# A change to a kernel

A Trainium2 kernel in Tile. Each change is traced through the code before it is run; then its result is given, and at the end why.

## The inputs

From the reference program:

~~~python
kernel_name = 'mk_conv_preact_d2_conv_nchw256_c8e142'
def setup_inputs(seed: int = 0):
    np.random.seed(seed)
    _w = jnp.asarray
    def _rec_inputs():
        import jax
        import jax.numpy as jnp
        _gk = jax.random.key(seed)
        x = -0.0003482 + 1 * jax.random.normal(jax.random.fold_in(_gk, 1), (8, 256, 96, 96), jnp.float32)
        return x
    x = _rec_inputs()
    def _L0_conv_setup():
        import jax, jax.numpy as jnp
        import numpy as np
        NUM_HEADS = 8
        EPS = 1e-12
        def pconv(x, w, b=None):
            y = jnp.einsum('bchw,oc->bohw', x, w)
            if b is not None:
                y = y + b[None, :, None, None]
            return y
        def l2_normalize_lastdim(z):
            n = jnp.sqrt(jnp.sum(jnp.real(z * jnp.conj(z)), axis=-1, keepdims=True))
            return z / jnp.maximum(n, EPS)
        key = jax.random.key(seed)
        ks = jax.random.split(key, 9)
        b, c, h, w = (8, 256, 96, 96)
        scale = 0.02
        x = jax.random.normal(ks[0], (b, c, h, w), dtype=jnp.float32)
        w1 = jax.random.normal(ks[1], (c, c), dtype=jnp.float32) * scale
        b1 = jax.random.normal(ks[2], (c,), dtype=jnp.float32) * scale
        w2 = jax.random.normal(ks[3], (c, c), dtype=jnp.float32) * scale
        b2 = jax.random.normal(ks[4], (c,), dtype=jnp.float32) * scale
        w3 = jax.random.normal(ks[5], (c, c), dtype=jnp.float32) * scale
        b3 = jax.random.normal(ks[6], (c,), dtype=jnp.float32) * scale
        w_out = jax.random.normal(ks[7], (c, c), dtype=jnp.float32) * scale
        temperature = jnp.ones((NUM_HEADS, 1, 1), dtype=jnp.float32)
        return {'x': x, 'w1': w1, 'b1': b1, 'w2': w2, 'b2': b2, 'w3': w3, 'b3': b3, 'w_out': w_out, 'temperature': temperature}
    _L0_conv_all = _L0_conv_setup()
    _L0_conv_in = {k: v for k, v in _L0_conv_all.items() if k in ('w1', 'b1', 'w2', 'b2', 'w3', 'b3', 'w_out', 'temperature', )}
    del _L0_conv_all
    def _L1_conv_setup():
        import jax, jax.numpy as jnp
        import numpy as np
        EPS = 1e-06
        key = jax.random.key(seed)
        ks = jax.random.split(key, 7)
        B, C, H, W = (8, 256, 128, 128)
        ratio = 8
        d = C // ratio
        x = jax.random.normal(ks[0], (B, C, H, W), dtype=jnp.float32)
        Wq = jax.random.normal(ks[1], (d, C), dtype=jnp.float32) * 0.05
        bq = jax.random.normal(ks[2], (d,), dtype=jnp.float32) * 0.05
        Wk = jax.random.normal(ks[3], (d, C), dtype=jnp.float32) * 0.05
        bk = jax.random.normal(ks[4], (d,), dtype=jnp.float32) * 0.05
        Wv = jax.random.normal(ks[5], (C, C), dtype=jnp.float32) * 0.05
        bv = jax.random.normal(ks[6], (C,), dtype=jnp.float32) * 0.05
        return {'x': x, 'Wq': Wq, 'bq': bq, 'Wk': Wk, 'bk': bk, 'Wv': Wv, 'bv': bv}
    _L1_conv_all = _L1_conv_setup()
    _L1_conv_in = {k: v for k, v in _L1_conv_all.items() if k in ('Wq', 'bq', 'Wk', 'bk', 'Wv', 'bv', )}
    del _L1_conv_all
    return {
        "x": x,
        "L0_conv_w1": _L0_conv_in["w1"],
        "L0_conv_b1": _L0_conv_in["b1"],
        "L0_conv_w2": _L0_conv_in["w2"],
        "L0_conv_b2": _L0_conv_in["b2"],
        "L0_conv_w3": _L0_conv_in["w3"],
        "L0_conv_b3": _L0_conv_in["b3"],
        "L0_conv_w_out": _L0_conv_in["w_out"],
        "L0_conv_temperature": _L0_conv_in["temperature"],
        "L1_conv_Wq": _L1_conv_in["Wq"],
        "L1_conv_bq": _L1_conv_in["bq"],
        "L1_conv_Wk": _L1_conv_in["Wk"],
        "L1_conv_bk": _L1_conv_in["bk"],
        "L1_conv_Wv": _L1_conv_in["Wv"],
        "L1_conv_bv": _L1_conv_in["bv"],
    }
~~~

## The kernel

This version passes the check below. Parts that the changes do not touch are left out, as marked.

~~~python
from contextlib import ExitStack
from math import pi, sin
import concourse.bass as bass
import concourse.tile as tile
from concourse import mybir
from concourse.masks import make_identity
from concourse._compat import with_exitstack
F32 = mybir.dt.float32
AF = mybir.ActivationFunctionType
ALU = mybir.AluOpType
AX = mybir.AxisListType
P = 128
KC = 2
HEAD = 32
D = 32
ROWS = 8
TR = 4
G = 4
NB8 = 8
NZ = 33
NH = 8
GN_EPS = 1e-5
NORM_EPS = 1e-12
KSUM_EPS = 1e-6
@with_exitstack
def two_layer_kernel(ctx: ExitStack, tc: tile.TileContext, x, w1t, b1, w2t, b2, w3, b3, wot, temp,
                     wqt, bq, wkt, bk, wvt, bv, gavg, gmat, tmat, out):
    nc = tc.nc
    B, C, H, W = x.shape
    HW = H * W
    NT = H // ROWS
    TW = ROWS * W
    CH = 384
    PR = CH // W
    NC = HW // CH
    NB = 4
    NS = NC // NB
    HB = W // 2
    AW = HW + 16
    LO = AW - 2 * NS * CH
    NG = H // 2 // G
    NQ = W // 32
    assert C == KC * P and H == W and TW == 2 * CH and NT == 2 * NS and NC == 2 * NT and W <= P and NG % 2 == 0 and TR == G
    assert C == 32 * NB8 and W == 32 * NQ and PR * W == CH and HB % PR == 0 and NG * 2 * G == H
    const = ctx.enter_context(tc.tile_pool(name="const", bufs=1))
    one = ctx.enter_context(tc.tile_pool(name="one", bufs=1))
    two = ctx.enter_context(tc.tile_pool(name="two", bufs=2))
    four = ctx.enter_context(tc.tile_pool(name="four", bufs=4))
    ring = ctx.enter_context(tc.tile_pool(name="ring", bufs=5))
    psum = ctx.enter_context(tc.tile_pool(name="psum", bufs=5, space=bass.MemoryType.PSUM))
    dram = ctx.enter_context(tc.tile_pool(name="dram", bufs=1, space=bass.MemoryType.DRAM))
    pacc = ctx.enter_context(tc.tile_pool(name="pacc", bufs=3, space=bass.MemoryType.PSUM))
    x_v = x.rearrange("b (k p) h w -> b p k (h w)", p=P)
    out_v = out.rearrange("b (k p) h w -> b p k (h w)", p=P)
    arenas = [const.tile([P, KC, AW], F32, name=f"arena{i}") for i in range(2)]
    def x_of(b):
        return arenas[b % 2]
    def y_of(b):
        return arenas[1 - b % 2]
    def acc_tile(name):
        return pacc.tile([P, 512], F32, tag="acc", name=name)
    def ring_tile(name):
        return ring.tile([P, 2 * NQ * (C + 2)], F32, tag="ring", name=name)
    def ps_tile(name):
        return psum.tile([P, 512], F32, tag="ps", name=name)
    def load_x(b, t):
        nc.sync.dma_start(out=x_of(b)[:, :, t * TW:(t + 1) * TW], in_=x_v[b, :, :, t * TW:(t + 1) * TW])
    SG = NB8 * 2 * W
    TO = 2 * SG + 4
    def staged(b, v, at=0):
        return x_of(b)[:, v % 2, at * SG:at * SG + SG + at]
    def turned(b):
        return [x_of(b)[:, c, TO:TO + 2 * NQ * C].rearrange("p (q r n) -> p q r n", q=NQ, r=2) for c in range(2)]
    def load_grouped(b, v):
        xs = x[b].rearrange("(c i) h w -> i c h w", i=32)
        if 2 * v == NG:
            m = H // 2
            f, g = (staged(b, v, i)[:, 0:C].rearrange("p (c w) -> p c w", c=NB8) for i in range(2))
            for q in range(NQ):
                s = slice(32 * q, 32 * q + 32)
                n = 32 if q else 31
                o = W + 1 - 32 * (q + 1)
# ... lines 83 to 86 left out
        for a in range(G):
            h, s = 2 * (G * v + a), slice(32 * a, 32 * a + 32)
            nc.sync.dma_start(out=f[s], in_=xs[:, :, h:h + 2].rearrange("p c r w -> p c (r w)"))
            if h:
# ... lines 91 to 96 left out
    ident = const.tile([P, P], F32, name="ident")
    make_identity(nc, ident)
    ones = const.tile([P, P], F32, name="ones")
    nc.vector.memset(ones, 1.0)
    mask4 = const.tile([P, D + 4], F32, name="mask4")
    nc.vector.memset(mask4, 0.0)
    gsel = const.tile([P, NZ, 4], F32, name="gsel")
    nc.vector.memset(gsel, 0.0)
    esel = const.tile([P, 4], F32, name="esel")
    nc.vector.memset(esel, 0.0)
    for j in range(4):
        s = slice(32 * j, 32 * j + 32)
        nc.vector.memset(mask4[s, 4 + j:5 + j], 1.0)
        nc.vector.memset(mask4[s, 12 + j:D + 4:4], 1.0)
        nc.vector.memset(esel[s, j:j + 1], 1.0 / HEAD)
    rep4 = const.tile([P, P], F32, name="rep4")
    sel8 = const.tile([P, 8 * D], F32, name="sel8")
    NX = 4
    WI = 15
    xT = const.tile([P, NX, 2, C + 2], F32, name="xT")
    gavg_sb = const.tile([P, P], F32, name="gavg_sb")
    gri = setup[:, 6 * W:6 * W + 2 * P]
    pw = const.tile([P, 1], F32, name="pw")
    nc.vector.memset(pw, 1.0)
    nc.vector.memset(pw[0:32], 0.5 ** 0.5)
    hw2 = const.tile([P, 1], F32, name="hw2")
    nc.vector.memset(hw2, -2.0 * HW)
    for m in range(KC):
        nc.vector.memset(hw2[32 * m:32 * m + 1], 2.0 * HW)
    epsb = const.tile([P, 1], F32, name="epsb")
    nc.vector.memset(epsb, GN_EPS)
    wo = const.tile([P, KC, C], F32, name="wo")
    wo_v = wot.rearrange("(n q) o -> q n o", q=HEAD)
    wkq0 = const.tile([P, KC, 2, D], F32, name="wkq0")
    b12 = const.tile([P, 2, P], F32, name="b12")
    b3col = const.tile([P, KC], F32, name="b3col")
    bkq4 = const.tile([P, 2], F32, name="bkq4")
    tcol = const.tile([P, KC], F32, name="tcol")
    def load_small():
        nc.gpsimd.memset(b12[0:64], 0.0)
        yield
        for c, v in enumerate((b1, b2)):
            for m in range(KC):
                nc.sync.dma_start(out=b12[32 * m:32 * m + 1, c, :], in_=v[m * P:(m + 1) * P].unsqueeze(0))
        yield
        for c, v in enumerate((bk, bq)):
            nc.sync.dma_start(out=bkq4[:, c:c + 1], in_=bass.AP(v.tensor, v.offset, [[0, 4], [1, 32], [1, 1]]))
        for k in range(KC):
            nc.sync.dma_start(out=tcol[:, k:k + 1], in_=bass.AP(temp.tensor, temp.offset + 4 * k, [[1, 4], [0, HEAD], [1, 1]]))
        yield
        for c, v in enumerate((wkt, wqt)):
            nc.sync.dma_start(out=wkq0[:, :, c, :], in_=v.rearrange("(k p) o -> p k o", p=P))
        nc.sync.dma_start(out=b3col, in_=b3.rearrange("(k p) -> p k", p=P))
        yield
        nc.sync.dma_start(out=wo[:, 0, :], in_=bass.AP(wot.tensor, wot.offset, [[C, 16], [HEAD * C, NH], [1, C]]))
        for j in range(16):
            nc.sync.dma_start(out=wo[NH * j:NH * j + NH, 1, :], in_=wo_v[HEAD - j if j else 16])
            if j % 4 == 3:
                yield
    csn = const.tile([P, 3, H], F32, name="csn")
    N = H // 2
# ... lines 158 to 163 left out
    rt = dram.tile([H, 2 * W], F32, name="rt")
    NP = NG
    RW = TR * (W + 2) + P - W
    rx = dram.tile([NP + 1, W, RW], F32, name="rx")
    xtd = dram.tile([2, NG // 2, P, 2 * NQ * C], F32, name="xtd")
    xtm = dram.tile([W, C], F32, name="xtm")
    def tables():
        pcs = ps_tile("pcs")
        for c in range(2):
            nc.tensor.matmul(pcs[0:H, c:c + 1], lhsT=csn[0:1, c, :], rhs=ones[0:1, 0:1], start=True, stop=True)
# ... lines 174 to 186 left out
        v = rt[0:N + 1, 1:]
        nc.sync.dma_start(out=rows[:, :, 1:W + 1], in_=bass.AP(v.tensor, v.offset, [[1, W], [2 * W, N + 1], [1, W]]))
        nc.scalar.copy(rows[:, :, 0:1], csn[0:W, 2, 0:N + 1].unsqueeze(2))
        nc.scalar.mul(rows[:, :, W + 1:W + 2], csn[0:W, 2, 0:N + 1].unsqueeze(2), -1.0)
        nc.scalar.copy(big[:, (N + 1) * (W + 2):], csn[0:W, 2, 0:P - W])
        yield
        for q in range(NQ):
            s = slice(32 * q, 32 * q + 32)
            v = big[s, 0:NP * TR * (W + 2)]
            src = bass.AP(v.tensor, v.offset, [list(v.ap[0]), [TR * (W + 2), NP], [1, RW]])
            nc.sync.dma_start(out=rx[0:NP].rearrange("i (j q) w -> q j i w", q=NQ)[q], in_=src)
        nc.sync.dma_start(out=rx[NP][:, 0:P + 2], in_=big[:, N * (W + 2):N * (W + 2) + P + 2])
# ... lines 199 to 201 left out
        for j in range(4):
# ... lines 203 to 205 left out
            nc.vector.tensor_copy(gsel[:, 32, j:j + 1], gri[:, o + 16:o + 17])
        nc.vector.reduce_sum(rep4[:, 0:D], ident.rearrange("p (j d) -> p d j", d=D), axis=AX.X)
        for j in range(1, 4):
            nc.vector.tensor_copy(rep4[:, 32 * j:32 * j + 32], rep4[:, 0:D])
        nc.vector.tensor_copy(sel8.rearrange("p (i d) -> p i d", d=D), rep4[:, 0:8].unsqueeze(2).to_broadcast([P, 8, D]))
        nc.vector.tensor_scalar_mul(csn[:, 0:2, N + 1:H], csn[:, 0:2, N + 1:H], -1.0)
        yield from load_small()
    def tm_tile(name):
        return four.tile([P, 2 * (C + 2)], F32, tag="tm", name=name)[0:W, 0:RW]
    def stats_chunk(st, b, c, k):
        nc.vector.bn_stats(out=st[:, k, c, :], in_=x_of(b)[:, k, c * CH:(c + 1) * CH])
    def new_stats(name):
        return one.tile([P, KC, NC, 6], F32, tag="st", name=name)
    def aggregate(mv, st, k):
        nc.vector.bn_aggr(out=mv[:, k, :], in_=st[:, k, :, :].rearrange("p n s -> p (n s)"))
    def group_norm(mv, name, first=2):
        yield first
        pm = ps_tile(f"gm_{name}")
        nc.tensor.matmul(pm[:, 0:KC], lhsT=gavg_sb, rhs=mv[:, :, 0], start=True, stop=True)
        pv = ps_tile(f"gv_{name}")
        nc.tensor.matmul(pv[:, 0:KC], lhsT=gavg_sb, rhs=mv[:, :, 1], start=True, stop=False)
        dm = two.tile([P, KC], F32, tag="dm", name=f"dm_{name}")
        nc.vector.tensor_sub(dm, mv[:, :, 0], pm[:, 0:KC])
        dv = two.tile([P, KC], F32, tag="dv", name=f"dv_{name}")
        nc.scalar.activation(dv, dm, AF.Square)
        nmean = two.tile([P, KC], F32, tag="nmean", name=f"nmean_{name}")
        nc.vector.tensor_scalar_mul(nmean, pm[:, 0:KC], -1.0)
        yield 1
        nc.tensor.matmul(pv[:, 0:KC], lhsT=gavg_sb, rhs=dv, start=False, stop=True)
        sd = two.tile([P, KC], F32, tag="sd", name=f"sd_{name}")
        nc.scalar.activation(sd, pv[:, 0:KC], AF.Sqrt, bias=epsb)
        rstd = two.tile([P, KC], F32, tag="rstd", name=f"rstd_{name}")
        nc.vector.reciprocal(rstd, sd)
        return nmean, rstd, dm
    s0 = {}
    R2 = 0.5 ** 0.5
    def finish(stage):
        for _ in stage:
            pass
    held = {}
    def release(key):
        if next(held.get(key, iter(())), None) is None:
            held.pop(key, None)
# ... lines 249 to 252 left out
    def place(u):
        own, k, o = places[u]
        return (x_of(0) if own else y_of(0))[0:W, k, o:o + 2 * N2]
    def first_loads():
        nc.sync.dma_start(out=t0[:, 0:2 * W], in_=tmat[0, :, W:3 * W])
        x0 = x_of(0)
        def load(lo, hi):
            nc.sync.dma_start(out=x0[:, :, lo * W:hi * W], in_=x_v[0, :, :, lo * W:hi * W])
        for lo, hi in ((0, 4), (H - 4, H), (4, 8), (H - 8, H - 4), (8, 16), (H - 16, H - 8)):
            load(lo, hi)
        yield
        load(16, 24)
        yield
        for lo in (H - 24, 24, H - 32):
            load(lo, lo + 8)
        yield
        for t in range(4, NT // 2):
# ... lines 270 to 272 left out
    def first_sums():
        b = 0
        x0 = x_of(0)
        acc = [acc_tile(f"acc{c}_{b}") for c in range(2)]
        CB = C + 2
        NU = H // 4
        eos, gs = {}, {}
        xr = x0[:, :, 0:HW].rearrange("p k (h w) -> p k h w", w=W)
        def mirrored(u):
            nr = 2 if u < NU else 1
            g = two.tile([P, CH], F32, tag="v16", name=f"g_{b}_{u}")[:, 0:KC * nr * W].rearrange("p (k r w) -> p k r w", k=KC, r=nr)
            h = H - 2 * u
            parts = [(g, xr[:, :, h:h - nr:-1])] if u else [(g[:, :, r:r + 1], xr[:, :, (H - r) % H:(H - r) % H + 1]) for r in range(nr)]
            for to, v in parts:
                nc.scalar.copy(to[:, :, :, 1:W], v[:, :, :, W - 1:0:-1])
                nc.scalar.copy(to[:, :, :, 0:1], v[:, :, :, 0:1])
            return g
        def turn(u):
# ... lines 291 to 295 left out
            for c in range(2):
                pt = ps_tile(f"x_{b}_{u}_{c}")
                for r in range(nr):
                    for k in range(KC):
                        v = g[:, k, r, :] if c else xr[:, k, 2 * u + r, :]
                        nc.tensor.transpose(pt[0:W, r * C + k * P:r * C + (k + 1) * P], v, ident)
                copy = nc.vector.tensor_copy if c else nc.scalar.copy
                copy(t[:, c * N2:c * N2 + nr * C], pt[0:W, 0:nr * C])
        def pair(u):
            nr = 2 if u < NU else 1
            eo = ring_tile(f"eo_{b}_{u}")[0:W, 0:2 * nr * CB].rearrange("p (q c n) -> p q c n", q=nr, c=2)
            f, g = (place(u)[:, c * N2:c * N2 + nr * C].rearrange("p (r n) -> p r n", r=nr) for c in range(2))
            e, o = (eo[:, :, c, 1:C + 1] for c in range(2))
            nc.gpsimd.memset(eo[:, :, :, 0:CB:CB - 1], 1.0 if u < NU else R2)
            if u in (0, NU):
                nc.gpsimd.memset(eo[:, 0, :, 0:CB:CB - 1], R2)
                nc.vector.tensor_scalar_mul(o[:, 0], g[:, 0], R2)
                nc.vector.scalar_tensor_tensor(e[:, 0], in0=f[:, 0], scalar=R2, in1=o[:, 0], op0=ALU.mult, op1=ALU.add)
                nc.vector.scalar_tensor_tensor(o[:, 0], in0=f[:, 0], scalar=R2, in1=o[:, 0], op0=ALU.mult, op1=ALU.subtract)
                e, o, f, g = (v[:, 1:] for v in (e, o, f, g))
            if u < NU:
                nc.gpsimd.tensor_add(e, f, g)
                nc.vector.tensor_sub(o, f, g)
            eos[u] = eo
        gs[0] = mirrored(0)
        turn(0)
        turn(1)
        pair(0)
        yield
        for u in range(NU + 1):
            if u + 2 <= NU:
                turn(u + 2)
            if u < NU:
                pair(u + 1)
            eo = eos.pop(u)
            for q in range(2 if u < NU else 1):
                products(acc, eo, q, W, u == 0 and q == 0, u == NU)
            yield
        s0[b] = acc, weights(b)
    def weights(b):
        wl = ring_tile(f"wl_{b}")[:, 0:6 * C].rearrange("p (k o) -> p k o", k=KC)
        for o, v in enumerate((w1t, w2t, w3)):
            nc.sync.dma_start(out=wl[:, :, o * C:(o + 1) * C], in_=v.rearrange("(k p) o -> p k o", p=P))
        return wl
    def products(acc, eo, q, np_, first, last):
        for c in range(2):
            for m in range(KC):
                nc.tensor.matmul(acc[c][:, m * (C + 1):m * (C + 1) + C + 1 - m * P],
                                 lhsT=eo[0:np_, q, c, 1 + m * P:1 + (m + 1) * P],
                                 rhs=eo[0:np_, q, c, m * (P + 1):C + 1 + m], start=(first and m == 0), stop=last,
                                 skip_group_check=True)
    def pair_sums(b):
        ready = {}
        def prepare(key, step):
            if key in (("turn", 10), ("pair", 10), ("turn", 11), ("turn", 12)):
                held[key] = step()
            else:
                finish(step())
        def make(u):
            ready[u] = pair(u)
            yield
        acc = [acc_tile(f"acc{c}_{b}") for c in range(2)]
        CB = C + 2
        wrap = two.tile([P, 2 * NB8], F32, tag="wrap", name=f"wrap_{b}")
        def turn_blocks(u):
            v, r = divmod(u, 2)
            t = turned(b)
            if u == NG:
                f, g = (staged(b, v, i)[0:W, 0:C].rearrange("p (c w) -> p c w", c=NB8) for i in range(2))
                nc.vector.tensor_copy(g[0:32, :, 31:32], f[0:32, :, 0:1])
                for i, src in enumerate((f, g[:, :, ::-1])):
                    nc.vector.transpose(out=t[i][0:W, 0, 0].rearrange("p (c i) -> p c i", c=NB8), in_=src)
                nc.sync.dma_start(out=xtm, in_=t[0][0:W, 0, 0])
                return
            f = staged(b, v, 0).rearrange("p (c r w) -> p c r w", c=NB8, r=2)
            if r == 0:
                g = staged(b, v, 1)
                nc.vector.tensor_copy(wrap, g[:, 0:SG:W])
                nc.vector.tensor_copy(g[:, W:SG + 1:W], wrap)
            o = SG + (1 - r) * W + 1
            g = x_of(b)[:, v % 2, o:o + SG].rearrange("p (c n) -> p c n", c=NB8)[:, :, W - 1::-1]
            for i, src in enumerate((f[:, :, r], g)):
                nc.vector.transpose(out=t[i][:, :, r].rearrange("p q (c i) -> p q c i", c=NB8),
                                    in_=src.rearrange("p c (q w) -> p q c w", q=NQ))
# ... lines 380 to 385 left out
        def pair(u):
            eo = ring_tile(f"eo_{b}_{u}").rearrange("p (q c n) -> p q c n", q=NQ, c=2)
            nq, np_ = (NQ, P) if u < NG else (1, W)
            ft, gt = (t[0:np_, 0:nq, u % 2] for t in turned(b))
            e, o = (eo[0:np_, 0:nq, c, 1:C + 1] for c in range(2))
            (nc.gpsimd if u < NG else nc.vector).memset(eo[0:np_, 0:nq, :, 0:CB:CB - 1], 1.0 if u < NG else R2)
            if u == 0:
                nc.gpsimd.memset(eo[0:32, 0:nq, :, 0:CB:CB - 1], R2)
            if u in (0, NG):
                w = R2 if u else pw
                if u:
                    nc.scalar.activation(o, gt, AF.Copy, scale=w)
                else:
                    nc.vector.tensor_scalar_mul(o, gt, w)
                nc.vector.scalar_tensor_tensor(e, in0=ft, scalar=w, in1=o, op0=ALU.mult, op1=ALU.add)
                nc.vector.scalar_tensor_tensor(o, in0=ft, scalar=w, in1=o, op0=ALU.mult, op1=ALU.subtract)
            else:
                nc.gpsimd.tensor_add(e, ft, gt)
                (nc.gpsimd if b and u % 2 else nc.vector).tensor_sub(o, ft, gt)
            return eo, nq, np_
        finish(turn_blocks(0))
        finish(make(0))
        finish(turn_blocks(1))
        if b:
            finish(make(1))
        yield
        for u in range(NG + 1):
            eo, nq, np_ = ready.pop(u)
            for q in range(nq):
                if q == 0 and u < NG and u + 1 not in ready:
                    prepare(("pair", u + 1), lambda u=u: make(u + 1))
                if q == 1 and u + 2 <= NG:
                    prepare(("turn", u + 2), lambda u=u: turn_blocks(u + 2))
                if (u, q) == (NG - 1, 1):
                    wl = weights(b)
                products(acc, eo, q, np_, u == 0 and q == 0, u == NG)
                yield
        s0[b] = acc, wl
    y0 = {}
    m0 = {}
    def attention(b):
        acc, wl = s0.pop(b)
        w12, w3n = wl[:, :, 0:2 * C], wl[:, :, 2 * C:3 * C]
        scr = [ring_tile(f"scr{i}_{b}") for i in range(3)]
        CW = 3 * P
        odd = scr[2][:, 4 * C:4 * C + CW]
        nc.scalar.copy(odd, acc[1][:, 1:CW + 1])
        mv = two.tile([P, KC, 2], F32, tag="mv", name=f"mv_a{b}")
        nc.vector.tensor_scalar_mul(mv[:, :, 0], acc[0][:, 0:CW + 2:CW + 1], 1.0 / HW)
        cov = scr[2][:, 0:4 * C].rearrange("p (c n) -> p c n", c=2)
        nc.vector.tensor_add(cov[:, 0, 0:CW], acc[0][:, 1:CW + 1], odd)
        yield 2
        dg = scr[1][:, 6 * P:8 * P].rearrange("p (k n) -> p k n", k=KC)
        nc.vector.tensor_mul(dg, cov[:, 0, 0:4 * P].rearrange("p (k n) -> p k n", k=KC)[:, :, 0:P],
                             ident.unsqueeze(1).to_broadcast([P, KC, P]))
        ss = two.tile([P, KC, 2], F32, tag="ss", name=f"ss_{b}")
        nc.vector.reduce_sum(ss[:, :, 0], dg, axis=AX.X)
        yield 1
        nc.vector.tensor_sub(cov[:, 1, 0:CW], acc[0][:, 1:CW + 1], odd)
        at = scr[1][:, 6 * P:6 * P + KC * (NZ + 3) * NH].rearrange("p (m n h) -> p m n h", m=KC, h=NH)
        nc.gpsimd.memset(at, 0.0)
        nc.vector.tensor_mul(ss[:, :, 1], mv[:, :, 0], mv[:, :, 0])
        nc.vector.scalar_tensor_tensor(mv[:, :, 1], in0=ss[:, :, 0], scalar=0.5 / HW, in1=ss[:, :, 1],
                                       op0=ALU.mult, op1=ALU.subtract)
        nc.vector.tensor_scalar_max(mv[:, :, 1], mv[:, :, 1], 0.0)
        nmean, rstd, dm = yield from group_norm(mv, f"a{b}", 3)
        dmm = two.tile([P, KC, 2], F32, tag="dmm", name=f"dmm_{b}")
        for c, v in enumerate((dm, mv[:, :, 0])):
            nc.vector.tensor_mul(dmm[:, :, c], v, rstd)
        yield 4
        pb = ps_tile(f"qkm_{b}")
        for k in range(KC):
            for m in range(KC):
                nc.tensor.matmul(pb[32 * m:32 * m + 2, 0:2 * P], lhsT=dmm[:, k, :],
                                 rhs=w12[:, k, :].rearrange("p (c n) -> p c n", c=2)[:, :, m * P:(m + 1) * P],
                                 start=(k == 0), stop=(k == KC - 1), skip_group_check=True)
        yield 1
        qkm = [scr[1][32 * m:32 * m + 2, 0:6 * P].rearrange("p (i c n) -> p i c n", i=3, c=2) for m in range(KC)]
        for m in range(KC):
            nc.vector.tensor_add(qkm[m][:, 0], b12[32 * m:32 * m + 2],
                                 pb[32 * m:32 * m + 2, 0:2 * P].rearrange("p (c n) -> p c n", c=2))
        yield 1
        for m in range(KC):
            nc.scalar.activation(qkm[m][:, 1], qkm[m][:, 0], AF.Copy, scale=hw2[32 * m:32 * m + 2])
            nc.vector.scalar_tensor_tensor(qkm[m][:, 2], in0=qkm[m][:, 0], scalar=hw2[32 * m:32 * m + 2], in1=qkm[m][:, 0],
                                           op0=ALU.mult, op1=ALU.mult)
        yield 1
        pt = ps_tile(f"covT_{b}")
        nc.tensor.transpose(pt[:, 0:P], cov[:, 1, P:2 * P], ident)
        nc.scalar.activation(cov[:, 1, CW:CW + P], pt[:, 0:P], AF.Copy, scale=rstd[:, 1:2])
        nc.vector.tensor_scalar_mul(cov[:, 0, 0:P], cov[:, 0, 0:P], rstd[:, 0:1])
        nc.vector.tensor_scalar(cov[:, 0, P:2 * P], cov[:, 0, P:2 * P], scalar1=rstd[:, 0:1], scalar2=2.0,
                                op0=ALU.mult, op1=ALU.mult)
        nc.vector.tensor_scalar_mul(cov[:, 0, 2 * P:CW], cov[:, 0, 2 * P:CW], rstd[:, 1:2])
        def block(c, k, m):
            i = (0, 1, 3, 2)[2 * k + m] * P
            return cov[:, c, i:i + P]
        yield 3
        prod = scr[0][:, 0:4 * C].rearrange("p (k n) -> p k n", k=KC)
        for m in range(KC):
            pv = ps_tile(f"cw_{b}_{m}")
            for k in range(m + 1):
                nc.tensor.matmul(pv, lhsT=block(0, k, m), rhs=w12[:, k, :], start=(k == 0), stop=(k == m))
            nc.vector.scalar_tensor_tensor(prod[:, m, :], in0=pv, scalar=rstd[:, m:m + 1], in1=w12[:, m, :],
                                           op0=ALU.mult, op1=ALU.mult)
            r = slice(32 * m, 32 * m + 2)
            part = prod[r, 0, :].rearrange("p (c n) -> p c n", c=2)[:, :, m * P:(m + 1) * P]
            nc.vector.tensor_add(part, part, qkm[m][:, 2])
            v = cov[:, 1, 0:C] if m == 0 else cov[:, 1, C:CW]
            nc.scalar.activation(v, v, AF.Copy, scale=rstd[:, m:m + 1])
            yield 1
        pu = ps_tile(f"cw2_{b}")
        for m in range(KC):
            for k in range(KC):
                nc.tensor.matmul(pu[:, m * C:(m + 1) * C], lhsT=block(1, k, m), rhs=w12[:, k, C:2 * C],
                                 start=(k == 0), stop=(k == KC - 1))
        cw2 = scr[2][:, 4 * C:6 * C].rearrange("p (k n) -> p k n", k=KC)
        for m in range(KC):
            nc.scalar.activation(cw2[:, m, :], pu[:, m * C:(m + 1) * C], AF.Copy, scale=rstd[:, m:m + 1])
        yield 2
        lg = [acc_tile(f"lg{m}_{b}")[:, 0:P] for m in range(KC)]
        for m in range(KC):
            r = slice(m * P, (m + 1) * P)
            for k in range(KC):
                nc.tensor.matmul(lg[m], lhsT=w12[:, k, r], rhs=cw2[:, k, r], start=(k == 0), stop=False)
            nc.tensor.matmul(lg[m], lhsT=qkm[m][:, 1, 0], rhs=qkm[m][:, 0, 1], start=False, stop=True)
            yield 1
        pk = ps_tile(f"ssk_{b}")
        for k in range(KC):
            nc.tensor.matmul(pk[:, 0:C], lhsT=ones, rhs=prod[:, k, C:2 * C], start=(k == 0), stop=(k == KC - 1))
        rk = scr[0][:, 4 * C:5 * C]
        nc.scalar.activation(rk, pk[:, 0:C], AF.Sqrt, scale=0.5 * HW)
        nc.vector.tensor_scalar_max(rk, rk, NORM_EPS)
        nc.vector.reciprocal(rk, rk)
        yield 1
        pq = ps_tile(f"ssq_{b}")
        for m in range(KC):
            r = slice(m * P, (m + 1) * P)
            for k in range(KC):
                nc.tensor.matmul(pq[:, m:m + 1], lhsT=prod[:, k, r], rhs=ones[:, 0:1], start=(k == 0), stop=(k == KC - 1))
        rq = one.tile([P, KC], F32, tag="rq", name=f"rq_{b}")
        nc.scalar.activation(rq, pq[:, 0:KC], AF.Sqrt, scale=0.5 * HW)
        nc.vector.tensor_scalar_max(rq, rq, NORM_EPS)
        nc.vector.reciprocal(rq, rq)
        nc.vector.scalar_tensor_tensor(rq, in0=rq, scalar=0.5 * HW, in1=tcol, op0=ALU.mult, op1=ALU.mult)
        yield 3
        ls = two.tile([P, KC, HEAD], F32, tag="l", name=f"l_{b}")
        for m in range(KC):
            for j in range(4):
                s = slice(32 * j, 32 * j + 32)
                nc.vector.tensor_mul(ls[s, m], lg[m][s, s], rk[s, m * P + 32 * j:m * P + 32 * j + 32])
        nc.vector.tensor_mul(ls, ls, rq.unsqueeze(2).to_broadcast([P, KC, HEAD]))
        nmax = two.tile([P, KC], F32, tag="nmax", name=f"nmax_{b}")
        nc.vector.reduce_max(nmax, ls, axis=AX.X, negate=True)
        yield 1
        ssum = two.tile([P, KC], F32, tag="ssum", name=f"ssum_{b}")
# ... lines 542 to 544 left out
        nc.vector.reciprocal(ssum, ssum)
        sbd = scr[0][:, 5 * C:6 * C].rearrange("p (m n) -> p m n", m=KC)
        nc.gpsimd.memset(sbd, 0.0)
        for j in range(4):
            s = slice(32 * j, 32 * j + 32)
            nc.vector.tensor_mul(sbd[s, :, s], ls[s], ssum[s].unsqueeze(2).to_broadcast([HEAD, KC, HEAD]))
        yield 4
        pa = ps_tile(f"at_{b}").rearrange("p (m n) -> p m n", m=KC)
        for m in range(KC):
            nc.tensor.matmul(pa[:, m, 0:4 * NZ], lhsT=sbd[:, m], rhs=gsel.rearrange("p n h -> p (n h)"), start=(m == 0), stop=True,
# ... lines 555 to 559 left out
        MZ = (NZ + 3) * NH
        mz = one.tile([P, KC, MZ], F32, tag="wbig", name=f"mz_{b}")
        nc.gpsimd.memset(mz[:, :, NZ * NH:MZ], 0.0)
        for k in range(KC):
            pm = ps_tile(f"mz_{b}_{k}")
            for m in range(KC):
                nc.tensor.matmul(pm[:, 0:NZ * NH], lhsT=w3n[:, m, k * P:(k + 1) * P],
                                 rhs=at[:, m, 0:NZ].rearrange("p n h -> p (n h)"), start=(m == 0), stop=(m == KC - 1))
            nc.vector.tensor_scalar_mul(mz[:, k, 0:NZ * NH], pm[:, 0:NZ * NH], rstd[:, k:k + 1])
            yield 1
        m0[b] = mz, nmean, at
    def b3_part(b):
        pg = ps_tile(f"b3_{b}")
        mz, nmean, at = m0.pop(b)
        atf = at.rearrange("p m n h -> p m (n h)")
        for c in range(3):
            for j, r in enumerate(blocks(c)):
                for k in range(KC):
                    nc.tensor.matmul(pg[r, c:c + 1], lhsT=columns(atf, k, c, j), rhs=b3col[:, k:k + 1],
                                     start=(c == 0 and k == 0), stop=(k == KC - 1), skip_group_check=True)
        beta = one.tile([P, 3], F32, tag="beta", name=f"beta_{b}")
        nc.vector.tensor_copy(beta, pg[:, 0:3])
        m0[b] = mz, nmean, beta
    def columns(t, k, c, j):
        return t[:, k, c * P:(c + 1) * P] if c < 2 else t[:, k, 2 * P:2 * P + 32]
    def blocks(c):
        return [slice(0, P)] if c < 2 else [slice(32 * j, 32 * j + 32) for j in range(4)]
    y1 = {}
    def rotate(b):
        y = y_of(b)[:, :, 0:HW].rearrange("p k (f h w) -> p k f h w", f=2, w=HB)
        ys = new_stats(f"ys_{b}").rearrange("p k n s -> p k (n s)")
        y1[b] = ys
        def load_r(i):
            tm = tm_tile(f"tm_{b}_{i}")
            o = (TR if i < NP else 1) * (W + 2) + P - W
            v = rx[i][:, 0:o]
            if b == 0 and i < NP:
                v = v.rearrange("(j q) w -> q j w", q=NQ)
            nc.sync.dma_start(out=tm[:, 0:o], in_=v)
            return tm
        order = [(c, h, h // TR) for h in range(0, N, 2) for c in range(2)] + [(0, N, NP)]
        area = x_of(b)
        slots = [area[0:W, k, o + 4 * C * i:o + 4 * C * (i + 1)].rearrange("p (c m) -> p c m", c=2)
                 for k, o, n in ((0, LO, 3), (1, LO, 3), (0, LO + 12 * C, 1)) for i in range(n)]
        assert LO + 16 * C <= AW and LO + 12 * C <= LO + NS * CH + 2 * CH
        xts, tms = {}, {}
        at_ = [0]
        def fetch():
# ... lines 608 to 611 left out
            h = 2 * i
            if h // TR not in tms:
                tms[h // TR] = load_r(h // TR)
            if b == 0:
# ... lines 616 to 623 left out
        def step(i):
            c, h, piece = order[i]
            tm, xt = tms[piece], xts[i // 2][:, c].rearrange("p (r n) -> p r n", r=2)
            rows = [0] if (c, h) in ((1, 0), (0, N)) else [0, 1]
            pu = (acc_tile if b and 3 <= i < 16 else ps_tile)(f"y_{b}_{c}_{h}")
            t = h % TR
            for r in rows:
# ... lines 631 to 638 left out
            v = src[:, :, :, 0:W] if c else src[:, :, :, W:0:-1]
            copy = (nc.scalar.copy, nc.vector.tensor_copy)[i % 2]
            copy(y[:, :, :, g:g + nr, :], v.rearrange("p k r (f w) -> p k f r w", f=2))
            copy(ys[:, :, g:g + nr], src[:, :, :, W if c else 0])
        def steps():
            for i in range(len(order)):
                while at_[0] < min(i // 2 + len(slots) - 1, len(order) // 2 + 1):
                    fetch()
                step(i)
                yield
        return fetch, steps()
    st1s, kxt = {}, {}
    def images(b):
        mz, nmean, beta = m0.pop(b)
        x, y = x_of(b), y_of(b)
        ys = y1.pop(b)[:, :, 0:H + 1]
        yz = y[:, :, 0:HW].rearrange("p k (f h w) -> p k f h w", f=2, w=HB)
        pg = ps_tile(f"zs_{b}")
        for c in range(3):
            for j, r in enumerate(blocks(c)):
                for k in range(KC):
                    nc.tensor.matmul(pg[r, c * (H + 1):(c + 1) * (H + 1)], lhsT=columns(mz, k, c, j), rhs=ys[:, k, :],
                                          start=(c == 0 and k == 0), stop=(k == KC - 1), skip_group_check=True)
        nc.vector.tensor_add(beta.unsqueeze(2), beta.unsqueeze(2),
                             pg[:, 0:3 * (H + 1)].rearrange("p (c h) -> p c h", c=3)[:, :, H:H + 1])
        sg = [xT[:, 1, 1, 0:H], xT[:, 1, 1, H:2 * H], xT[:, 2, 0, 0:H]]
        for c in range(3):
            nc.vector.scalar_tensor_tensor(sg[c], in0=csn[:, 1, :], scalar=beta[:, c:c + 1],
                                           in1=pg[:, c * (H + 1):c * (H + 1) + H], op0=ALU.mult, op1=ALU.add)
        tab = [xT[:, 0, c, 0:2 * H].rearrange("p (t h) -> p t h", t=2) for c in range(2)]
        tab16 = xT[:, 1, 0, 0:H]
        for i, (c, o, op) in enumerate(((0, 1, ALU.add), (0, 1, ALU.subtract), (1, 0, ALU.subtract), (1, 0, ALU.add))):
            nc.vector.scalar_tensor_tensor(tab[i // 2][:, i % 2, :], in0=csn[:, 0, :], scalar=beta[:, c:c + 1], in1=sg[o],
                                           op0=ALU.mult, op1=op)
        nc.vector.tensor_scalar_mul(tab16, csn[:, 0, :], beta[:, 2:3])
        nc.vector.tensor_mul(sg[2], sg[2], sg[2])
        kxt[b] = [four.tile([P, 2 * (C + 2)], F32, tag="tm", name=f"xt{i}_{b}")[:, 0:2 * (C + 2)].rearrange(
# ... lines 676 to 679 left out
        mv = two.tile([P, KC, 2], F32, tag="mv", name=f"mv_b{b}")
        def apply(out, k, c, j, i):
            f, o = divmod(PR * i, HB)
            nc.tensor.matmul(out[:, 0:CH].rearrange("p (h q) -> p h q", q=PR), lhsT=columns(mz, k, c, j),
                             rhs=yz[:, k, f, :, o:o + PR], start=(k == 0), stop=(k == KC - 1), skip_group_check=True)
        def project(i, e):
            n = slice(i * CH, (i + 1) * CH)
            for m in range(KC):
                po = (ps_tile if m and b + 1 < B and i >= WI - 1 else acc_tile)(f"po_{b}_{i}_{m}")
                for k in range(KC):
                    nc.tensor.matmul(po[:, 0:CH], lhsT=wo[:, k, m * P:(m + 1) * P], rhs=e[:, k, :],
                                     start=(k == 0), stop=(k == KC - 1))
                nc.vector.tensor_add(x[:, m, n], x[:, m, n], po[:, 0:CH])
                if i == NC - 1:
                    stats_chunk(st1, b, i, m)
                    aggregate(mv, st1, m)
            if i < NC - 1:
                for m in range(KC):
                    stats_chunk(st1, b, i, m)
        pending = []
        for i in range(NC):
            if i % 8 == 0:
                v16 = []
                p16 = [ps_tile(f"z16_{b}_{i + t}") for t in (0, 4)]
                for t in range(2):
                    for k in range(KC):
                        for j, r in enumerate(blocks(2)):
                            apply(p16[t][r], k, 2, j, i + 4 * t + j)
                for t in range(2):
                    v = two.tile([P, CH], F32, tag="v16", name=f"v16_{b}_{i + 4 * t}")
# ... lines 710 to 714 left out
                    v16.append(v)
            if i % 2 == 0 and 3 + i // 2 < NT:
                for t in range(0 if i == 0 else 3 + i // 2, 4 + i // 2):
                    load_x(b, t)
            if b + 1 < B and i in (12, 13):
                load_grouped(b + 1, i - 12)
            e = ring_tile(f"e_{b}_{i}")[:, 0:4 * CH].rearrange("p (t n) -> p t n", t=4)
            for c in range(2):
                pz = ps_tile(f"z_{b}_{i}_{c}")
                for k in range(KC):
                    apply(pz, k, c, 0, i)
# ... lines 726 to 738 left out
        for p in pending:
            yield 1
            project(*p)
        st1s[b] = mv
    l1 = {}
    def layer1(b):
        mv = st1s.pop(b)
        own = ring_tile(f"own_{b}")
        bvs = own[:, C + 4:2 * C + 4]
        nc.sync.dma_start(out=bvs, in_=bv.partition_broadcast(P))
        nmean, rstd, _ = yield from group_norm(mv, f"b{b}")
        wkq = one.tile([P, KC, 2, D], F32, tag="wkq", name=f"wkq_{b}")
        wvs = one.tile([P, KC, C], F32, tag="wbig", name=f"wvs_{b}")
        nc.sync.dma_start(out=wvs, in_=wvt.rearrange("(k p) o -> p k o", p=P))
        for k in range(KC):
            nc.scalar.activation(wkq[:, k], wkq0[:, k], AF.Copy, scale=rstd[:, k:k + 1])
        warm = one.tile([P, 1], F32, tag="warm", name=f"warm_{b}")
        nc.scalar.activation(warm, epsb, AF.Exp)
        yield 1
        pb = ps_tile(f"l1b_{b}")
        for c in range(2):
            for k in range(KC):
                for j in range(NB):
                    nc.tensor.matmul(pb[32 * j:32 * j + 32, c:c + 1], lhsT=wkq[:, k, c], rhs=nmean[:, k:k + 1],
                                     start=(k == 0), stop=(k == KC - 1))
        bkqs = one.tile([P, 2], F32, tag="bkqs", name=f"bkqs_{b}")
        nc.vector.tensor_add(bkqs, bkq4, pb[:, 0:2])
        x = x_of(b)
        def columns_of(s, j):
            return (s, 2 * NS - 1 - s, 2 * NS + s, NC - 1 - s)[j] * CH
        ex = y_of(b)[:, :, LO:LO + NS * CH]
        def kq(c, s):
            k, i = ((s // 2, s % 2) if s < 4 else (0, s - 2)) if c == 0 else ((1, s + 2) if s < 4 else (0, s))
            o = LO + NS * CH + i * CH
            return y_of(b)[:, k, o:o + CH]
        def rest(c, s):
            e = ex[:, c, s * CH:(s + 1) * CH]
            u = two.tile([P, CH], F32, tag="v16", name=f"spu_{b}_{c}_{s}")
            nc.vector.tensor_scalar(u, e, scalar1=-1.0, scalar2=-1.0, op0=ALU.mult, op1=ALU.add)
            nc.vector.scalar_tensor_tensor(u, in0=u, scalar=1.0, in1=e, op0=ALU.add, op1=ALU.add)
            return u
# ... lines 780 to 801 left out
        def log(c, s):
            e = ex[:, c, s * CH:(s + 1) * CH]
            nc.scalar.activation(e, e, AF.Ln, bias=ones[:, 0:1])
        def close(c, s):
            nc.vector.tensor_add(kq(c, s), kq(c, s), ex[:, c, s * CH:(s + 1) * CH])
        kx = acc_tile(f"kx_{b}")
        def add_kx(i, xt, kT):
            for j in range(NB):
                nc.tensor.matmul(kx[32 * j:32 * j + 32, 0:C + 1], lhsT=kT[:, 32 * j:32 * j + 32],
                                 rhs=xt[j // 2][:, j % 2, 0:C + 1], start=(i == 0), stop=(i == NS * CH // P - 1))
# ... lines 812 to 872 left out
        ksum = one.tile([P, 1], F32, tag="ksum", name=f"ksum_{b}")
        nc.vector.tensor_copy(ksum, pt[:, C:C + 1])
        kse = one.tile([P, 1], F32, tag="kse", name=f"kse_{b}")
# ... lines 876 to 888 left out
        rec = two.tile([P, CH], F32, tag="v16", name=f"rec_{b}")
# ... lines 890 to 897 left out
    def weave(stage, other):
        due = 0
        for n in stage:
            due += n
            while due >= 1:
                next(other, None)
                due -= 1
    def output(b, x, kq, rec, am, columns_of, fetch=None, sums=None, mixed=None):
        def select(s, pd, half=2):
            t, g = divmod(s, 4)
            n = slice(CH // 2 if half == 1 else 0, CH if half else CH // 2)
            nc.tensor.matmul(pd[:, n], lhsT=sel8[32 * g:32 * g + 32, t * P:(t + 1) * P], rhs=rec[32 * g:32 * g + 32, n],
                             start=True, stop=True, skip_group_check=True)
            return pd
        alone = b + 1 == B
        def qn(s):
            return kq(1, s) if alone or s < 2 else xT[:, s - 2].rearrange("p c n -> p (c n)")[:, 0:CH]
        def normalize(s, pd):
            nc.vector.tensor_mul(qn(s), kq(1, s), pd[:, 0:CH])
# ... lines 917 to 935 left out
        for s in range(NS):
            for m in range(KC):
# ... lines 938 to 943 left out
                for j in range(NB):
# ... lines 945 to 947 left out
                    else:
                        t = two.tile([P, CH], F32, tag="v16", name=f"po_{b}_{s}_{m}_{j}")
# ... lines 950 to 967 left out
    def mix(b, chain, turns):
        for n in chain:
            for _ in range(n):
                next(turns, None)
                yield
        nc.vector.tensor_copy(y1[b][:, :, H:H + 1], m0[b][1].unsqueeze(2))
        for _ in turns:
            yield
        b3_part(b)
    E = mybir.EngineType
    with tc.manual_schedule(engines={E.PE, E.DVE, E.Pool, E.SP, E.Activation}):
        sums, loads, parts = first_sums(), first_loads(), tables()
# ... lines 980 to 1004 left out
_OUT = ((8, 256, 96, 96), 'float32')
def kernel(x, L0_conv_w1, L0_conv_b1, L0_conv_w2, L0_conv_b2, L0_conv_w3, L0_conv_b3, L0_conv_w_out,
# ... lines 1007 to 1012 left out
    def t(a):
        return _np.ascontiguousarray(_np.asarray(a).T)
# ... lines 1015 to 1035 left out
    for name, a in ins:
        a = _np.ascontiguousarray(a)
        arrays[f"in_{name}_dram"] = a
        args.append(nc.dram_tensor(f"in_{name}_dram", a.shape, _mybir.dt.from_np(a.dtype),
                                   kind="ExternalInput").ap())
    shape, dtype = _OUT
    args.append(nc.dram_tensor("out_0_dram", shape, _mybir.dt.from_np(_np.dtype(dtype)),
# ... lines 1043 to 1048 left out
~~~

## The check

Each version is built for the chip and then run in the instruction-level simulator with its race detector on. The run must end, and the outputs must be finite and agree with the reference within bounds. A version can fail by a data race, a semaphore race, a deadlock, NaN or inf, wrong values, a read of memory that it has not written, or a refusal by the build. The simulator fills memory that was never written with NaN and refuses most reads of bytes that still belong to an earlier tile. Tile gives a tile its slot at its first write; tiles of one tag take their slots in the order in which the code first writes them, while other ready work may be reordered; a deadlock over slots is found when the kernel is built.

## Change 1, to the kernel above

~~~diff
--- before.py
+++ after.py
@@ -10,6 +10,7 @@
 ALU = mybir.AluOpType
 AX = mybir.AxisListType
 P = 128
+HP = 64
 KC = 2
 HEAD = 32
 D = 32
@@ -339,10 +340,19 @@
         return wl
     def products(acc, eo, q, np_, first, last):
         for c in range(2):
-            for m in range(KC):
-                nc.tensor.matmul(acc[c][:, m * (C + 1):m * (C + 1) + C + 1 - m * P],
-                                 lhsT=eo[0:np_, q, c, 1 + m * P:1 + (m + 1) * P],
-                                 rhs=eo[0:np_, q, c, m * (P + 1):C + 1 + m], start=(first and m == 0), stop=last,
+            v = eo[0:np_, q, c]
+            for m in range(4):
+                if m == 3:
+                    to, of = C + 2, bass.AP(v.tensor, v.offset, [list(v.ap[0]), [C - HP + 1, 2], [1, HP + 1]])
+                    n = 2 * (HP + 1)
+                else:
+                    to, n = ((0, 3 * HP + 1), (HP + 1, 3 * HP + 1), (C + 3, P + 1))[m] if not first else ((0, C + 2), (0, C + 2), (C + 2, P + 2))[m]
+                    lo = to - (m // 2) * (P + 2)
+                    of = v[:, lo:lo + n]
+                o = acc[c][m % 2 * HP:m % 2 * HP + HP, to:to + n]
+                if m == 3:
+                    o = o.rearrange("p (f n) -> p f n", f=2)
+                nc.tensor.matmul(o, lhsT=v[:, 1 + m * HP:1 + (m + 1) * HP], rhs=of, start=(first and m < 2), stop=last,
                                  skip_group_check=True)
     def pair_sums(b):
         ready = {}
@@ -427,16 +437,21 @@
         acc, wl = s0.pop(b)
         w12, w3n = wl[:, :, 0:2 * C], wl[:, :, 2 * C:3 * C]
         scr = [ring_tile(f"scr{i}_{b}") for i in range(3)]
-        CW = 3 * P
-        odd = scr[2][:, 4 * C:4 * C + CW]
+        KB = C + 2
+        CW = KB + P
+        odd = scr[2][:, 4 * KB:4 * KB + CW]
         nc.scalar.copy(odd, acc[1][:, 1:CW + 1])
         mv = two.tile([P, KC, 2], F32, tag="mv", name=f"mv_a{b}")
-        nc.vector.tensor_scalar_mul(mv[:, :, 0], acc[0][:, 0:CW + 2:CW + 1], 1.0 / HW)
-        cov = scr[2][:, 0:4 * C].rearrange("p (c n) -> p c n", c=2)
+        for i in range(2):
+            h = slice(HP * i, HP * i + HP)
+            o = (C + 1) * i
+            nc.vector.tensor_scalar_mul(mv[h, 0:1, 0], acc[0][h, o:o + 1], 1.0 / HW)
+        nc.vector.tensor_scalar_mul(mv[:, 1:2, 0], acc[0][:, CW + 1:CW + 2], 1.0 / HW)
+        cov = scr[2][:, 0:4 * KB].rearrange("p (c n) -> p c n", c=2)
         nc.vector.tensor_add(cov[:, 0, 0:CW], acc[0][:, 1:CW + 1], odd)
         yield 2
         dg = scr[1][:, 6 * P:8 * P].rearrange("p (k n) -> p k n", k=KC)
-        nc.vector.tensor_mul(dg, cov[:, 0, 0:4 * P].rearrange("p (k n) -> p k n", k=KC)[:, :, 0:P],
+        nc.vector.tensor_mul(dg, cov[:, 0].rearrange("p (k n) -> p k n", k=KC)[:, :, 0:P],
                              ident.unsqueeze(1).to_broadcast([P, KC, P]))
         ss = two.tile([P, KC, 2], F32, tag="ss", name=f"ss_{b}")
         nc.vector.reduce_sum(ss[:, :, 0], dg, axis=AX.X)
@@ -448,7 +463,15 @@
         nc.vector.scalar_tensor_tensor(mv[:, :, 1], in0=ss[:, :, 0], scalar=0.5 / HW, in1=ss[:, :, 1],
                                        op0=ALU.mult, op1=ALU.subtract)
         nc.vector.tensor_scalar_max(mv[:, :, 1], mv[:, :, 1], 0.0)
-        nmean, rstd, dm = yield from group_norm(mv, f"a{b}", 3)
+        yield 1
+        pf = ps_tile(f"cf_{b}")[:, 0:4 * HP].rearrange("p (c i n) -> p c i n", c=2, n=HP)
+        pg = ps_tile(f"cg_{b}")[:, 0:2 * HP].rearrange("p (c n) -> p c n", n=HP)
+        for c in range(2):
+            for to, h, o in ((pf[:, c, 0], 0, 0), (pf[:, c, 1], 0, KB), (pg[:, c], HP, KB)):
+                nc.tensor.transpose(to, cov[h:h + HP, c, o:o + P], ident[h:h + HP, h:h + HP])
+        nc.scalar.copy(cov[HP:P].rearrange("p c (k n) -> p c k n", k=KC)[:, :, :, 0:HP], pf[HP:P])
+        nc.vector.tensor_copy(cov[0:HP, :, 3 * HP:4 * HP], pg[0:HP])
+        nmean, rstd, dm = yield from group_norm(mv, f"a{b}", 2)
         dmm = two.tile([P, KC, 2], F32, tag="dmm", name=f"dmm_{b}")
         for c, v in enumerate((dm, mv[:, :, 0])):
             nc.vector.tensor_mul(dmm[:, :, c], v, rstd)
@@ -476,9 +499,9 @@
         nc.vector.tensor_scalar_mul(cov[:, 0, 0:P], cov[:, 0, 0:P], rstd[:, 0:1])
         nc.vector.tensor_scalar(cov[:, 0, P:2 * P], cov[:, 0, P:2 * P], scalar1=rstd[:, 0:1], scalar2=2.0,
                                 op0=ALU.mult, op1=ALU.mult)
-        nc.vector.tensor_scalar_mul(cov[:, 0, 2 * P:CW], cov[:, 0, 2 * P:CW], rstd[:, 1:2])
+        nc.vector.tensor_scalar_mul(cov[:, 0, KB:CW], cov[:, 0, KB:CW], rstd[:, 1:2])
         def block(c, k, m):
-            i = (0, 1, 3, 2)[2 * k + m] * P
+            i = (0, P, CW, KB)[2 * k + m]
             return cov[:, c, i:i + P]
         yield 3
         prod = scr[0][:, 0:4 * C].rearrange("p (k n) -> p k n", k=KC)
@@ -491,7 +514,7 @@
             r = slice(32 * m, 32 * m + 2)
             part = prod[r, 0, :].rearrange("p (c n) -> p c n", c=2)[:, :, m * P:(m + 1) * P]
             nc.vector.tensor_add(part, part, qkm[m][:, 2])
-            v = cov[:, 1, 0:C] if m == 0 else cov[:, 1, C:CW]
+            v = cov[:, 1, 0:C] if m == 0 else cov[:, 1, KB:CW]
             nc.scalar.activation(v, v, AF.Copy, scale=rstd[:, m:m + 1])
             yield 1
         pu = ps_tile(f"cw2_{b}")
@@ -499,7 +522,7 @@
             for k in range(KC):
                 nc.tensor.matmul(pu[:, m * C:(m + 1) * C], lhsT=block(1, k, m), rhs=w12[:, k, C:2 * C],
                                  start=(k == 0), stop=(k == KC - 1))
-        cw2 = scr[2][:, 4 * C:6 * C].rearrange("p (k n) -> p k n", k=KC)
+        cw2 = scr[2][:, 4 * KB:4 * KB + 2 * C].rearrange("p (k n) -> p k n", k=KC)
         for m in range(KC):
             nc.scalar.activation(cw2[:, m, :], pu[:, m * C:(m + 1) * C], AF.Copy, scale=rstd[:, m:m + 1])
         yield 2
~~~

### Trace

**Step 1. Hunks.**
- `HP = 64` is new.
- `products`: four matmuls per `c`, each writing 64 partitions of PSUM `acc[c]` (tag "acc", one bank). New column ranges, a hand-built `rhs` pattern for m=3, `start=(first and m < 2)`.
- `attention` head: `KB`=258, `CW`=386; `odd`, `cov` and the `mv` reads move.
- `dg` reads `cov[:, 0]` as two blocks of 258.
- New PSUM tiles `pf`, `pg` (tag "ps"), six transposes, two copies into `cov`.
- `block`, the `rstd` scalings and `cw2` move to `KB` offsets.

**Step 2. `products`, first trip.** `v` has 258 columns: column 0 and column 257 hold the memset constant, channel n is at column 1+n. `lhsT` for m holds channels 64m..64m+63.
- m=0: partitions 0-63, acc columns 0:258, `lo`=0, `v[0:258]`, start.
- m=1: partitions 64-127, columns 0:258, start.
- m=2: partitions 0-63, `to`=258, n=130, `lo`=258-130=128, `v[128:258]`, columns 258:388.
- m=3: partitions 64-127, columns 258:388 as two runs of 65; `rhs` steps 193, so `v[0:65]` and `v[193:258]`.

Does one start clear another group's bits? The Trainium skill, page "PSUM — Partial Sum Buffer", states that `first_mm` clears the bits of the whole bank only on the quadrants written, and that a later matmul without it overwrites where bits are clear. m=0 clears quadrants 0-1 and m=1 clears quadrants 2-3. m=2 and m=3 use columns disjoint from 0:258, so they overwrite. All of `acc[c][:, 0:388]` is written on this trip, and 388 ≤ 512.

**Step 3. Middle and last trips.**
- m=0: columns 0:193 from `v[0:193]`: the constant and channels 0..191. Columns 193:258 keep first-trip partial sums.
- m=1: columns 65:258 from `v[65:258]`: channels 64..255 and the constant at 257. Columns 0:65 keep partial sums.
- m=2: `to`=259, n=129, `lo`=129, `v[129:258]`: channels 128..255 at columns 259..386, the constant at 387. On the first trip column 258+j held `v[128+j]`, so 259 held `v[129]`; the two mappings agree.
- m=3: unchanged. Column 258 is the constant, 259..322 are channels 0..63, 323..386 are channels 192..255, 387 is the constant.

The last trip differs only in `stop` and `np_`=96. Both `o` and `of` for m=3 have shape [.,2,65], and `rhs` stays inside its row, ending at column 257.

**Step 4. Means.** `mv[0:64,0,0]` reads column 0, which m=0 accumulates fully. `mv[64:128,0,0]` reads column 257, full from m=1. `mv[:,1,0]` reads `CW+1`=387, full from m=2 and m=3. All three are complete sums.

**Step 5. `cov` layout.** `cov[:, c, j]` takes acc column j+1 for j in 0:386, all written per step 2. In `scr[2]` (2·3·258=1548 columns), `cov` is 0:1032 with 516 per `c`, `odd` is 1032:1418 and `cw2` is 1032:1544; these fit. The transposed block `cov[:,1,386:514]` ends below 516. Complete entries:
- partitions 0-63: columns 0:192 (channels 0..191), and 258:386 (rows 128..191 by channels 128..255);
- partitions 64-127: columns 64:256, 258:322 (rows 192..255 by channels 0..63), and 322:386 (by channels 192..255).

Three blocks are missing: lower half 0:64, upper half 192:256, and lower half 258:322, which must become rows 192..255 by channels 128..191. The diagonal read by `dg` lies at column p and 258+p; for p≥64 these are 64..127 and 322..385, complete. The other entries are finite, so multiplying them by 0 gives 0.

**Step 6. Fill-in values.**
- `pf[:,c,0]` is the transpose of `cov[0:64,c,0:128]`; its partitions 64-127 hold rows 64..127 by channels 0..63, copied to the lower half 0:64.
- `pf[:,c,1]` transposes `cov[0:64,c,258:386]`; its lower half holds rows 192..255 by channels 128..191, copied to the lower half 258:322.
- `pg[:,c]` transposes `cov[64:128,c,258:386]`; its upper half holds rows 0..63 by channels 192..255, copied to the upper half 192:256.

Both `acc[0]` and `acc[1]` are Gram sums of one operand with itself, so their sum and difference are symmetric and the three fills match step 5.

**Step 7. Hazards around the fill.** The ScalarE copy overwrites `cov[64:128,:,258:322]`, which the `pg` transposes read. The transposes are written first, so Tile has a write-after-read dependency on `scr[2]` to order. The `h`=0 and `h`=64 transposes are different row tiles. The PSUM page warns that different row tiles must not write one bank together; here they go to `pf` and `pg`, separate live tiles in separate banks. Operand partitions match: `cov[h:h+64]` with `ident[h:h+64, h:h+64]`, output [128,64] from partition 0, fp32. ScalarE reads `pf` and VectorE reads `pg`, so no two readers share a bank. Each copy reads only columns that the transposes wrote, and each has at most three free dimensions. The transposes into one tile use disjoint columns and nothing accumulates onto them afterwards. Their TensorE neighbours include the `rotate` steps (partly left out) and `pm` in `group_norm`, which take their own tiles.

**Step 8. Concurrent column tiles in `products`.** m=0/m=2 and m=1/m=3 write disjoint partitions of one bank with the same rows 0:`np_`. The same page allows different column tiles on one bank at once. Each output starts at partition 0 or 64, which the Trainium skill, page "TensorE: Matmul & The Clock Gate", lists among legal tile positions.

**Step 9. Later reads.** `block` gives offsets 0, 128, 386, 258. `block(0,0,1)` is 128:256, complete after the fill, and `block(·,1,1)` is 258:386. `block(1,1,0)` is 386:514, written by the activation from `pt`, whose source `cov[:,1,128:256]` is read after the fill. `block(0,1,0)` is never read since k ≤ m. Scalings cover 0:256 and 258:386; columns 256 and 257 are written but unused. `cw2` overwrites `odd` after its last read in `tensor_sub`. `at` and `dg` remain in `scr[1]`.

**Step 10. Slots and yields.** The old `yield 3` becomes `yield 1` plus `yield 2`, so the number of interleaved turns is the same. `pf` and `pg` take two of the five "ps" slots and are released by copies that follow directly in the ScalarE and VectorE streams, with inputs all produced earlier. No cycle follows from the printed lines. The driver under `manual_schedule` and parts of `step` and `fetch` are left out.

**Step 11. Weighing.** No fault follows from the traced lines: bits, column mappings, symmetric fills and bounds agree. The riskiest new access is m=2 and m=3 accumulating without their own start, closed by `start=(first and m < 2)` together with first-trip ranges 0:258 and 258:388 being disjoint. Next come the row-tile transposes, closed by the separate `pg = ps_tile(...)`. The remaining risk is a build refusal of the new operand shapes or slot pressure in the omitted driver. The version is expected to pass.

Verdict before the run: it passes the check (chance of passing: 77 in 100).

### Result

The version passed the check. It also gave the right result on a Trainium2 chip.

## Why change 1 passed

A near version failed with a data race:

~~~text
PsumBankConflict: PSUM bank conflict (core 0): PE WRITE(cf_0_1279) and the earlier PE WRITE(cf_0_1279) both use PSUM bank 3, partitions 0-31, and nothing orders them: the earlier instruction is PE instruction #650 and engine PE is only synchronized with PE instructions through #632. PSUM collision: two Tensor Engine matmuls from different row tiles (stationary operands at SBUF partitions 0 and 64, tiling mode 64x128) write the same PSUM bank quadrant (partitions 0-127 and 0-127) without ordering. The PE array runs different row tiles of one tiling mode concurrently; on trn2 this is NRT error 1004 (PSUM_COLLISION) at 4 or more fp32 columns per matmul and silently wrong sums at 1-2 columns.
[cut]
~~~

From that version to this one:

~~~diff
--- before.py
+++ after.py
@@ -465,10 +465,11 @@
         nc.vector.tensor_scalar_max(mv[:, :, 1], mv[:, :, 1], 0.0)
         yield 1
-        pf = ps_tile(f"cf_{b}")[:, 0:6 * HP].rearrange("p (c i n) -> p c i n", c=2, n=HP)
+        pf = ps_tile(f"cf_{b}")[:, 0:4 * HP].rearrange("p (c i n) -> p c i n", c=2, n=HP)
+        pg = ps_tile(f"cg_{b}")[:, 0:2 * HP].rearrange("p (c n) -> p c n", n=HP)
         for c in range(2):
-            for i, (h, o) in enumerate(((0, 0), (0, KB), (HP, KB))):
-                nc.tensor.transpose(pf[:, c, i], cov[h:h + HP, c, o:o + P], ident[h:h + HP, h:h + HP])
-        nc.scalar.copy(cov[HP:P].rearrange("p c (k n) -> p c k n", k=KC)[:, :, :, 0:HP], pf[HP:P, :, 0:2])
-        nc.vector.tensor_copy(cov[0:HP, :, 3 * HP:4 * HP], pf[0:HP, :, 2])
+            for to, h, o in ((pf[:, c, 0], 0, 0), (pf[:, c, 1], 0, KB), (pg[:, c], HP, KB)):
+                nc.tensor.transpose(to, cov[h:h + HP, c, o:o + P], ident[h:h + HP, h:h + HP])
+        nc.scalar.copy(cov[HP:P].rearrange("p c (k n) -> p c k n", k=KC)[:, :, :, 0:HP], pf[HP:P])
+        nc.vector.tensor_copy(cov[0:HP, :, 3 * HP:4 * HP], pg[0:HP])
         nmean, rstd, dm = yield from group_norm(mv, f"a{b}", 2)
         dmm = two.tile([P, KC, 2], F32, tag="dmm", name=f"dmm_{b}")
~~~

The easiest place to break was the six transposes that fill the missing blocks of `cov`. Each reads 64 partitions, `cov[h:h + HP, c, o:o + P]` with `ident[h:h + HP, h:h + HP]`, so `h`=0 and `h`=HP are different row tiles. The rule is on the Trainium skill page "PSUM — Partial Sum Buffer": different row tiles may not access one bank at the same time, and software must keep them apart. The message agrees: "stationary operands at SBUF partitions 0 and 64, tiling mode 64x128".

The near version cut `pf` as `0:6 * HP` and wrote all three transposes of each `c` into `pf[:, c, i]`, one tile and one bank. The message names that tile twice, `cf_0_1279`, in bank 3. The pair is likely the `(HP, KB)` transpose and a neighbouring `h`=0 one. Disjoint columns did not help, since the rule goes by bank and quadrant.

The passing version adds `pg = ps_tile(f"cg_{b}")` and sends `(pg[:, c], HP, KB)` there, so `pf` receives only the four `h`=0 transposes and `pg` the two `h`=64 ones. Separately, `start=(first and m < 2)` clears the written-bits once per half, and the first-trip ranges 0:258 and 258:388 are disjoint. The chip run gave the right result.

The trace in hindsight. Step 7 decided it: it identified the `h`=0 and `h`=64 transposes as different row tiles and closed the risk with the separate tiles `pf` and `pg`, the line that the near version lacked. Steps 2 and 3 closed the accumulation risk with correct column ranges.

Step 10 rested partly on left-out lines (the driver, `step`, `fetch`), and step 7 did so for the TensorE neighbours in `rotate`. The pass settles the two doubts of step 11: the build accepted the new operand shapes, including the two-run `rhs` for m=3, and the two extra "ps" tiles caused no slot deadlock.

To carry over. When a change adds matmuls or transposes whose operands cover only part of the partitions, list each one's starting SBUF partition, its tiling mode and its PSUM tile, and check that different row tiles of one tiling mode never write the same PSUM bank quadrant unordered, even at disjoint columns.
